# A change to a kernel

A Trainium2 kernel in Tile for eight cores. Each change is traced through the code before it is run; then its result is given, and at the end why.

## The inputs

From the reference program:

~~~python
kernel_name = 'mk_early_fusion_d2_tok_img1024_r4_016a52'
~~~

The reference program's inputs, by name, type and shape, before any split over the cores:

~~~text
x: bfloat16 [32, 3, 96, 96]
txt: bfloat16 [32, 32, 256]
L0_tok_w: bfloat16 [256, 768]
L0_tok_b: bfloat16 [256]
L0_tok_cls_token: bfloat16 [256]
L0_tok_pos: bfloat16 [37, 256]
L0_attn_WQ: bfloat16 [256, 256]
L0_attn_bQ: bfloat16 [256]
L0_attn_WK: bfloat16 [256, 256]
L0_attn_bK: bfloat16 [256]
L0_attn_WV: bfloat16 [256, 256]
L0_attn_bV: bfloat16 [256]
L0_attn_WO: bfloat16 [16, 256]
L0_attn_bO: bfloat16 [256]
L0_ffn_Wr: bfloat16 [256, 8]
L0_ffn_br: bfloat16 [8]
L0_ffn_W1: bfloat16 [8, 256, 512]
L0_ffn_b1: bfloat16 [8, 512]
L0_ffn_W2: bfloat16 [8, 512, 256]
L0_ffn_b2: bfloat16 [8, 256]
L1_attn_c_attn_w: bfloat16 [256, 768]
L1_attn_c_attn_b: bfloat16 [768]
L1_attn_c_proj_w: bfloat16 [256, 256]
L1_attn_c_proj_b: bfloat16 [256]
L1_ffn_w1: bfloat16 [1024, 256]
L1_ffn_conv_w: bfloat16 [1024, 1, 3]
L1_ffn_conv_b: bfloat16 [1024]
L1_ffn_w2: bfloat16 [256, 1024]
~~~

## The kernel

This version passes the check below.

~~~python
from contextlib import ExitStack
import concourse.bass as bass
import concourse.tile as tile
from concourse import mybir
F32 = mybir.dt.float32
BF = mybir.dt.bfloat16
I16 = mybir.dt.int16
ACT = mybir.ActivationFunctionType
ALU = mybir.AluOpType
AX = mybir.AxisListType
PSUM = bass.MemoryType.PSUM
S = 69
NB = 4
G = 2
nb = NB // G
T = nb * S
MAGIC = 12582912.0
CORES = ("core_a", "core_b", "hbm")
def input_shard_spec():
    return {"x": (CORES, None, None, None), "txt": (CORES, None, None)}
def kernel(tc, ins, outs):
    with ExitStack() as st:
        cst = st.enter_context(tc.tile_pool(name="cst", bufs=1))
        wk = st.enter_context(tc.tile_pool(name="wk", bufs=2))
        ps = [st.enter_context(tc.tile_pool(name=f"ps{g}", bufs=8 // G, space=PSUM)) for g in range(G)]
        _body(tc, tc.nc, ins, outs[0], cst, wk, ps)
def _body(tc, nc, ins, out, cst, wk, pss):
    act, dve, pe, pool, sp = nc.scalar, nc.vector, nc.tensor, nc.gpsimd, nc.sync
    n = [0]
    def ct(shape, dt=BF):
        n[0] += 1
        return cst.tile(shape, dt, name=f"c{n[0]}", tag=f"c{n[0]}")
    cur = [0]
    def mm():
        return pss[cur[0]].tile([128, 512], F32, name="mm", tag="mm")
    def mmb():
        return pss[cur[0]].tile([128, 1024], BF, name="mmb", tag="mm")
    def wt(name, shape, dt=F32, bufs=1):
        return wk.tile(shape, dt, name=name, tag=f"{name}{cur[0]}", bufs=bufs)
    def on(g, fn, *a):
        cur[0] = g
        return fn(*a)
    groups = [list(range(g * nb, g * nb + nb)) for g in range(G)]
    act.preload_act_table_set("natural_log_exp_and_others")
    X = cst.tile([48, 24, 96], BF, name="X", tag="X")
    x = ins["x"]
    wtok = ct([128, 2, 768])
    txt = ct([128, 256])
    pos = ct([37, 256])
    va_ = ct([12, 128])
    vb_ = ct([48, 128])
    def xload(eng, b, c):
        eng.dma_start(out=X[16 * c:16 * c + 16, 6 * b:6 * b + 6, :],
                      in_=x[b, c, :, :].rearrange("(r y) w -> y r w", y=16))
    def rows(eng, t, r0, k, off, cnt):
        eng.dma_start(out=t[r0:r0 + cnt, :], in_=ins[k][off:off + 128 * cnt].rearrange("(r f) -> r f", f=128))
    def kp(k):
        return ins[k][:, :].rearrange("(t p) f -> p t f", p=128)
    wnat = ct([128, 2, 3, 256])
    sp.dma_start(out=wtok[:], in_=kp("L0_tok_w"))
    for c in range(3):
        xload(sp, 0, c)
        xload(pool, 2, c)
    for c in range(3):
        xload(sp, 1, c)
        xload(pool, 3, c)
    rows(pool, va_, 0, "L0_tok_b", 0, 2)
    rows(pool, va_, 2, "L0_tok_cls_token", 0, 2)
    sp.dma_start(out=pos[:], in_=ins["L0_tok_pos"][:, :])
    sp.dma_start(out=txt[:], in_=ins["txt"][:, :, :].rearrange("b t d -> (b t) d"))
    rows(sp, va_, 4, "L0_attn_bQ", 0, 2)
    rows(sp, va_, 6, "L0_attn_bK", 0, 2)
    for i, k in enumerate(("WQ", "WK", "WV")):
        sp.dma_start(out=wnat[:, :, i, :], in_=kp("L0_attn_" + k))
    rows(sp, va_, 8, "L0_attn_bV", 0, 2)
    rows(sp, va_, 10, "L0_attn_bO", 0, 2)
    wo = ct([128, 256])
    sp.dma_start(out=wo[:], in_=ins["L0_attn_WO"][:, :].unsqueeze(0).to_broadcast([8, 16, 256]))
    wr = ct([128, 2, 8])
    sp.dma_start(out=wr[:], in_=kp("L0_ffn_Wr"))
    br = ct([1, 8])
    sp.dma_start(out=br[:], in_=ins["L0_ffn_br"][:].rearrange("(o f) -> o f", o=1))
    b2 = ct([8, 256])
    sp.dma_start(out=b2[:], in_=ins["L0_ffn_b2"][:, :])
    sp.dma_start(out=vb_[16:48, :], in_=ins["L0_ffn_b1"][:, :].rearrange("e (c f) -> (e c) f", f=128))
    rows(sp, vb_, 0, "L1_attn_c_attn_b", 0, 6)
    rows(sp, vb_, 6, "L1_attn_c_proj_b", 0, 2)
    rows(sp, vb_, 8, "L1_ffn_conv_b", 0, 8)
    w1n = ct([128, 8, 256])
    sp.dma_start(out=w1n[:], in_=kp("L1_ffn_w1"))
    w2n = ct([128, 2, 1024])
    sp.dma_start(out=w2n[:], in_=kp("L1_ffn_w2"))
    cw = ct([128, 8, 3])
    sp.dma_start(out=cw[:], in_=ins["L1_ffn_conv_w"][:, :, :].rearrange("(t p) o f -> p t (o f)", p=128))
    W1 = ct([128, 8, 2, 512])
    W2 = ct([128, 8, 4, 256])
    wnat1 = ct([128, 2, 3, 256])
    wp1 = ct([128, 2, 256])
    for q in range(4):
        e0 = 2 * q
        sp.dma_start(out=W1[:, e0:e0 + 2].rearrange("p e t f -> p (e t) f"),
                     in_=ins["L0_ffn_W1"][e0:e0 + 2, :, :].rearrange("e (t p) f -> p (e t) f", p=128))
        sp.dma_start(out=W2[:, e0:e0 + 2].rearrange("p e t f -> p (e t) f"),
                     in_=ins["L0_ffn_W2"][e0:e0 + 2, :, :].rearrange("e (t p) f -> p (e t) f", p=128))
    sp.dma_start(out=wnat1[:].rearrange("p t a f -> p t (a f)"), in_=kp("L1_attn_c_attn_w"))
    sp.dma_start(out=wp1[:], in_=kp("L1_attn_c_proj_w"))
    idf = ct([128, 128], F32)
    dve.memset(idf[:], 0.0)
    pool.affine_select(out=idf[:], in_=idf[:], compare_op=ALU.not_equal, fill=1.0, base=0,
                       pattern=[[-1, 128]], channel_multiplier=1)
    idb = ct([128, 128])
    dve.tensor_copy(idb[:], idf[:])
    mean_m = ct([128, 128])
    dve.memset(mean_m[:], 1.0 / 256.0)
    onesf = ct([128, 128], F32)
    dve.memset(onesf[:], 1.0)
    monesf = ct([128, 128], F32)
    dve.memset(monesf[:], -1.0)
    oner = ct([1, S])
    dve.memset(oner[:], 1.0)
    zer = ct([1, 512])
    dve.memset(zer[:], 0.0)
    eps = ct([128, 1], F32)
    dve.memset(eps[:], 1e-5)
    VA = {}
    for l in range(2):
        for b in range(NB):
            v = ct([S, 16, 17])
            dve.memset(v[:, :, 16:17], 1.0)
            VA[l, b] = v
    def padw(src, i, eng):
        d = ct([128, 2, 16, 32])
        dve.memset(d[:], 0.0)
        eng.tensor_copy(d[:, :, :, 0:16], src[:, :, i, :].rearrange("p t (h d) -> p t h d", d=16))
        return d
    wT = cst.tile([48, 2, 16, 128], BF, name="wT", tag="wT")
    for dt in range(2):
        v = wtok[:, dt, :].rearrange("p (cy x) -> p x cy", x=16)
        for r in range(2):
            ps = mmb()
            for px in range(8):
                pe.transpose(ps[0:48, px * 128:px * 128 + 128], v[:, 8 * r + px], idb[:])
            (act.copy if r else dve.tensor_copy)(wT[:, dt, 8 * r:8 * r + 8].rearrange("p a f -> p (a f)"), ps[0:48, :])
    vT = ct([128, 12], F32)
    ps = mmb()
    pe.transpose(ps[:, 0:12], va_[:], idb[0:12, 0:12])
    dve.tensor_copy(vT[:], ps[:, 0:12])
    hT = [ct([128, 2, nb, S], F32) for g in range(G)]
    posb = ct([128, 2, 37], F32)
    for dt in range(2):
        ps = mmb()
        pe.transpose(ps[:, 0:37], pos[:, dt * 128:dt * 128 + 128], idb[0:37, 0:37])
        dve.tensor_scalar(posb[:, dt, 1:37], ps[:, 1:37], vT[:, dt:dt + 1], None, ALU.add)
        dve.tensor_scalar(posb[:, dt, 0:1], ps[:, 0:1], vT[:, 2 + dt:3 + dt], None, ALU.add)
        ps = mmb()
        pe.transpose(ps[:, 0:128], txt[:, dt * 128:dt * 128 + 128], idb[:])
        for g in range(G):
            dve.tensor_copy(hT[g][:, dt, :, 0:1], posb[:, dt, 0:1].unsqueeze(1).to_broadcast([128, nb, 1]))
            act.copy(hT[g][:, dt, :, 37:69], ps[:, 0:128].rearrange("p (b t) -> p b t", b=4)[:, g * nb:g * nb + nb])
    Xv = X[:].rearrange("p r (w s) -> p r w s", s=16)
    for g in range(G):
        cur[0] = g
        for dt in range(2):
            ps = mm()
            w = 36 * nb
            for px in range(16):
                pe.matmul(ps[:, 0:w], lhsT=wT[:, dt, px], rhs=Xv[:, 6 * nb * g:6 * nb * g + 6 * nb, :, px],
                          start=px == 0, stop=px == 15)
            dve.tensor_tensor(hT[g][:, dt, :, 1:37], ps[:, 0:w].rearrange("p (b n) -> p b n", b=nb),
                              posb[:, dt, 1:37].unsqueeze(1).to_broadcast([128, nb, 36]), ALU.add)
    selp = ct([128, 2, 4, 32])
    dve.memset(selp[:], 0.0)
    dve.tensor_copy(selp[:, :, :, 0:16], idb[:].rearrange("p (s i d) -> p s i d", s=2, i=4))
    def padcols(cols, cnt):
        src = ct([128, cnt])
        dve.tensor_copy(src[:], cols)
        d = ct([128, cnt, 2], F32)
        ps = mm()
        for s in range(2):
            pe.matmul(ps[:, s * cnt:s * cnt + cnt], lhsT=selp[:, s].rearrange("p i d -> p (i d)"), rhs=src[:],
                      start=True, stop=True)
        dve.tensor_copy(d[:], ps[:, 0:2 * cnt].rearrange("p (s k) -> p k s", s=2))
        return d
    wpf0 = lambda kt, dt: wo[:, dt * 128:dt * 128 + 128]
    wpf1 = lambda kt, dt: wp1[:, kt, dt * 128:dt * 128 + 128]
    def cvec(wfn, bcols, ocols, oscale):
        vb = ct([128, 2])
        dve.tensor_copy(vb[:], bcols)
        c = ct([128, 2], F32)
        ps = mm()
        for dt in range(2):
            for kt in range(2):
                pe.matmul(ps[:, dt:dt + 1], lhsT=wfn(kt, dt), rhs=vb[:, kt:kt + 1], start=kt == 0, stop=kt == 1)
        dve.scalar_tensor_tensor(c[:], ocols, oscale, ps[:, 0:2], ALU.mult, ALU.add)
        return c
    rsum = ct([S, 2, NB, 16], F32)
    RS = {(l, b): rsum[:, l, b] for l in range(2) for b in range(NB)}
    def layernorm(h):
        hb = wt("hb", [128, 2, T], BF)
        sq = wt("sq", [128, 2, T], BF)
        pool.tensor_copy(hb[:], h)
        act.activation(sq[:], h, ACT.Square)
        ps = mm()
        pm, pq = ps[:, 0:T], ps[:, 256:256 + T]
        for src, p in ((hb, pm), (sq, pq)):
            for kt in range(2):
                pe.matmul(p, lhsT=mean_m[:], rhs=src[:, kt], start=kt == 0, stop=kt == 1)
        m2 = wt("m2", [128, T])
        act.activation(m2[:], pm, ACT.Square)
        var = wt("var", [128, T])
        dve.scalar_tensor_tensor(var[:], m2[:], -1.0, pq, ALU.mult, ALU.add)
        act.activation(var[:], var[:], ACT.Ln, bias=eps[:])
        rs = wt("rs", [128, T], BF)
        act.activation(rs[:], var[:], ACT.Exp, scale=-0.5)
        xc = wt("xc", [128, 2, T], BF)
        dve.tensor_tensor(xc[:], h, pm.unsqueeze(1).to_broadcast([128, 2, T]), ALU.subtract)
        xn = wt("xn", [128, 2, T], BF)
        dve.tensor_tensor(xn[:], xc[:], rs[:].unsqueeze(1).to_broadcast([128, 2, T]), ALU.mult)
        return xn
    def exp_true_max(E, KT, Q1, i, c0, fill):
        sc = mm()
        p0 = 32 * i
        for j in range(4):
            pe.matmul(sc[0:S, j * S:j * S + S], lhsT=Q1[p0:p0 + 32, j, c0:c0 + S],
                      rhs=KT[p0:p0 + 32, j, c0:c0 + S], start=True, stop=True)
        s = wt("safes", [S, 4, S])
        act.activation(s[:].rearrange("p j k -> p (j k)"), sc[0:S, 0:4 * S], ACT.Copy, scale=0.25)
        pool.affine_select(out=s[:], in_=s[:], compare_op=ALU.is_ge, fill=fill, base=0,
                           pattern=[[0, 4], [-1, S]], channel_multiplier=1)
        m = wt("safem", [S, 4])
        dve.tensor_reduce(m[:], s[:], AX.X, ALU.max)
        dve.tensor_tensor(s[:], s[:], m[:].unsqueeze(2).to_broadcast([S, 4, S]), ALU.subtract)
        eb = wt("safee", [S, 4, S], BF)
        act.activation(eb[:], s[:], ACT.Exp)
        ps = mmb()
        for j in range(4):
            pe.transpose(ps[0:S, j * 128:j * 128 + S], eb[:, j], idb[0:S, 0:S])
        dve.tensor_copy(E[:, i], ps[0:S, 0:512].rearrange("p (j q) -> p j q", j=4)[:, :, 0:S])
    def attention(h, l, bs, wq, wk_, bqk, wv, wpf, cv, safe):
        xn = layernorm(h)
        Q1 = wt("Q1", [128, 4, T], BF)
        KT = wt("KT", [128, 4, T], BF)
        for j in range(4):
            for w, dst, r in ((wq, Q1, 0), (wk_, KT, 2)):
                ps = mm()
                for kt in range(2):
                    pe.matmul(ps[:, 0:T], lhsT=w[:, kt, 4 * j:4 * j + 4].rearrange("p h d -> p (h d)"),
                              rhs=xn[:, kt], start=kt == 0, stop=kt == 1)
                bias = bqk[:, r + j // 2, j % 2:j % 2 + 1]
                if r:
                    act.activation(dst[:, j], ps[:, 0:T], ACT.Identity, bias=bias)
                else:
                    dve.tensor_scalar(dst[:, j], ps[:, 0:T], bias, None, ALU.add)
        zT = wt("zT", [128, 2, T], BF)
        for bi, b in enumerate(bs):
            c0 = bi * S
            ps = mm()
            for kt in range(2):
                pe.matmul(ps[0:S, 0:256], lhsT=xn[:, kt, c0:c0 + S], rhs=wv(kt), start=kt == 0, stop=kt == 1)
            va = VA[l, b]
            act.copy(va[:, :, 0:16], ps[0:S, 0:256].rearrange("p (h d) -> p h d", d=16))
            E = wt("E", [S, 4, 4, S], BF, 3)
            for i in range(4):
                if safe:
                    exp_true_max(E, KT, Q1, i, c0, -1e30 if l else -1e5)
                    continue
                sc = mm()
                p0 = 32 * i
                for j in range(4):
                    pe.matmul(sc[0:S, j * S:j * S + S], lhsT=KT[p0:p0 + 32, j, c0:c0 + S],
                              rhs=Q1[p0:p0 + 32, j, c0:c0 + S], start=True, stop=True)
                act.activation(E[:, i].rearrange("p j q -> p (j q)"), sc[0:S, 0:4 * S], ACT.Exp, scale=0.25)
                pool.affine_select(out=E[:, i], in_=E[:, i], compare_op=ALU.is_ge, fill=0.0, base=0,
                                   pattern=[[0, 4], [1, S]], channel_multiplier=-1)
            ps = mm()
            for i in range(4):
                for j in range(4):
                    h16 = 4 * j + i
                    pe.matmul(ps[0:S, h16 * 17:h16 * 17 + 17], lhsT=E[:, i, j, :], rhs=va[:, h16, :],
                              start=True, stop=True)
            av = ps[0:S, 0:272].rearrange("p (h d) -> p h d", d=17)
            r = (wt("safer", [S, 16]) if safe else RS[l, b])[:]
            dve.reciprocal(r, av[:, :, 16])
            zn = wt("zn", [S, 16, 16], BF, 2)
            dve.tensor_tensor(zn[:], av[:, :, 0:16], r.unsqueeze(2).to_broadcast([S, 16, 16]), ALU.mult)
            ps = mmb()
            for kt in range(2):
                pe.transpose(ps[:, kt * 128:kt * 128 + S],
                             zn[:, 8 * kt:8 * kt + 8].rearrange("p h d -> p (h d)"), idb[0:S, 0:S])
            act.copy(zT[:, :, c0:c0 + S], ps[:, 0:256].rearrange("p (k q) -> p k q", k=2)[:, :, 0:S])
        hn = wt("hn", [128, 2, T], F32, 2)
        for dt in range(2):
            ps = mm()
            for kt in range(2):
                pe.matmul(ps[:, 0:T], lhsT=wpf(kt, dt), rhs=zT[:, kt], start=kt == 0, stop=kt == 1)
            dve.scalar_tensor_tensor(hn[:, dt], ps[:, 0:T], cv[:, dt:dt + 1], h[:, dt], ALU.add, ALU.add)
        return hn[:]
    def moe(h, b2c, sel, prio, vB, vBn):
        xn = layernorm(h)
        ps = mm()
        lg = ps[0:S, 0:nb * 8].rearrange("p (b e) -> p b e", e=8)
        for bi in range(nb):
            c0 = bi * S
            pe.matmul(lg[:, bi], lhsT=oner[0:1, :], rhs=br[0:1, :], start=True, stop=False)
            for kt in range(2):
                pe.matmul(lg[:, bi], lhsT=xn[:, kt, c0:c0 + S], rhs=wr[:, kt], start=False, stop=kt == 1)
        def hidden(e, pr):
            ps = mm()
            for k in range(2):
                c = 2 * pr + k
                for kt in range(2):
                    pe.matmul(ps[:, k * T:k * T + T], lhsT=W1[:, e, kt, c * 128:c * 128 + 128], rhs=xn[:, kt],
                              start=kt == 0, stop=kt == 1)
            return ps
        def relu(ps, e, pr):
            hr = wt("hr", [128, 2, T], BF, 6)
            for k in range(2):
                c = 16 + 4 * e + 2 * pr + k
                if pr:
                    dve.tensor_scalar(hr[:, k], ps[:, k * T:k * T + T], vBn[:, c:c + 1], None, ALU.max)
                else:
                    act.activation(hr[:, k], ps[:, k * T:k * T + T], ACT.Relu, bias=vB[:, c:c + 1])
            return hr
        mx = wt("mx", [S, nb])
        dve.tensor_reduce(mx[:], lg, AX.X, ALU.max)
        d = wt("d", [S, nb, 8])
        dve.tensor_tensor(d[:], lg, mx[:].unsqueeze(2).to_broadcast([S, nb, 8]), ALU.subtract)
        ex = wt("ex", [S, nb, 8])
        act.activation(ex[:], d[:], ACT.Exp)
        w = wt("w", [S, nb, 8])
        dve.scalar_tensor_tensor(w[:], d[:], 0.0, prio[:, 0:nb], ALU.is_ge, ALU.mult)
        wm = wt("wm", [S, nb])
        dve.tensor_reduce(wm[:], w[:], AX.X, ALU.max)
        se = wt("se", [S, nb])
        dve.tensor_reduce(se[:], ex[:], AX.X, ALU.add)
        pm = wt("pm", [S, nb])
        dve.reciprocal(pm[:], se[:])
        oh = wt("oh", [S, nb, 8])
        dve.tensor_tensor(oh[:], w[:], wm[:].unsqueeze(2).to_broadcast([S, nb, 8]), ALU.is_equal)
        gt = wt("gt", [S, nb, 8], BF)
        dve.tensor_tensor(gt[:], oh[:], pm[:].unsqueeze(2).to_broadcast([S, nb, 8]), ALU.mult)
        early = {(e, pr): relu(hidden(e, pr), e, pr) for e in range(2) for pr in range(2)}
        ps = mmb()
        for bi in range(nb):
            pe.transpose(ps[0:8, bi * 128:bi * 128 + S], gt[:, bi], idb[0:S, 0:S])
        gT = wt("gT", [8, nb, S], BF)
        act.copy(gT[:], ps[0:8, 0:nb * 128].rearrange("p (b q) -> p b q", b=nb)[:, :, 0:S])
        gTf = gT[:].rearrange("p b q -> p (b q)")
        y = mm()
        yv = y[:, 0:2 * T].rearrange("p (t q) -> p t q", t=2)
        pe.matmul(y[:, 0:2 * T], lhsT=zer[0:1, 0:128], rhs=zer[0:1, 0:2 * T], start=True, stop=False,
                  skip_group_check=True)
        for dt in range(2):
            pe.matmul(yv[:, dt], lhsT=b2c[:, dt * 128:dt * 128 + 128], rhs=gTf, start=False, stop=False,
                      skip_group_check=True)
        gb = wt("gb", [128, 8, T], BF)
        for e in range(0, 8, 2):
            ps = mm()
            for k in range(2):
                pe.matmul(ps[:, k * T:k * T + T], lhsT=sel[:, e + k], rhs=gTf, start=True, stop=True)
            act.copy(gb[:, e:e + 2].rearrange("p e q -> p (e q)"), ps[:, 0:2 * T])
        for e in range(8):
            for pr in range(2):
                hg = wt("hg", [128, 2, T], BF, 4)
                if (e, pr) in early or pr == 0:
                    hr = early[e, pr] if (e, pr) in early else relu(hidden(e, pr), e, pr)
                    (dve if e % 2 else pool).tensor_tensor(
                        hg[:], hr[:], gb[:, e].unsqueeze(1).to_broadcast([128, 2, T]), ALU.mult)
                else:
                    ps = hidden(e, pr)
                    for k in range(2):
                        c = 16 + 4 * e + 2 * pr + k
                        dve.scalar_tensor_tensor(hg[:, k], ps[:, k * T:k * T + T], vBn[:, c:c + 1], gb[:, e],
                                                 ALU.max, ALU.mult)
                for k in range(2):
                    for dt in range(2):
                        pe.matmul(yv[:, dt], lhsT=W2[:, e, 2 * pr + k, dt * 128:dt * 128 + 128], rhs=hg[:, k],
                                  start=False, stop=e == 7 and pr == 1 and k == 1, skip_group_check=True)
        hn = wt("hn", [128, 2, T], F32, 2)
        dve.tensor_tensor(hn[:], yv, h, ALU.add)
        return hn[:]
    def ternary(wn, q):
        wf = wn[:].rearrange("p a f -> p (a f)")
        junk = cst.tile([128, 2304], BF, name="junk", tag="X")[:, 0:2048]
        s = ct([128, 2], F32)
        dve.tensor_scalar(junk, wf, 0.0, 0.0, ALU.max, ALU.add, accum_out=s[:, 0:1])
        dve.tensor_scalar(junk, wf, 0.0, 0.0, ALU.min, ALU.add, accum_out=s[:, 1:2])
        ps = mm()
        for i, m in enumerate((onesf, monesf)):
            pe.matmul(ps[:, 0:1], lhsT=m[:], rhs=s[:, i:i + 1], start=i == 0, stop=i == 1)
        mn = ct([128, 1], F32)
        dve.tensor_scalar(mn[:], ps[:, 0:1], 1.0 / 262144.0, 1e-5, ALU.mult, ALU.max)
        th = ct([128, 2], F32)
        dve.tensor_scalar(th[:, 0:1], mn[:], 0.5, None, ALU.mult)
        dve.tensor_scalar(th[:, 1:2], mn[:], -0.5, None, ALU.mult)
        dve.tensor_scalar(junk, wf, th[:, 1:2], None, ALU.is_lt)
        dve.scalar_tensor_tensor(q, wf, th[:, 0:1], junk, ALU.is_gt, ALU.subtract)
        return mn
    def prep_ffn():
        q = cst.tile([128, 2, 2048], BF, name="q", tag="wT")
        mn1 = ternary(w1n, q[:, 0])
        mn2 = ternary(w2n, q[:, 1])
        w1T = ct([128, 8, 2, 128])
        w2T = ct([128, 8, 2, 128])
        q1v = q[:, 0].rearrange("p (m k d) -> p m k d", m=8, k=2)
        q2v = q[:, 1].rearrange("p (t m d) -> p m t d", t=2, m=8)
        for v, dst in ((q1v, w1T), (q2v, w2T)):
            for r in range(2):
                ps = mmb()
                for i in range(8):
                    m, k = divmod(r * 8 + i, 2)
                    pe.transpose(ps[:, i * 128:i * 128 + 128], v[:, m, k], idb[:])
                (act.copy if r else dve.tensor_copy)(dst[:, 4 * r:4 * r + 4].rearrange("p m k d -> p (m k d)"), ps[:])
        return w1T, w2T, mn1, mn2
    mine = ct([S, NB, 256])
    def ffn1(h, mn1):
        hk = wt("hk", [S, nb, 256])
        st6 = wt("st6", [S, nb, 6])
        mv = wt("mv", [S, nb, 2])
        for bi in range(nb):
            ps = mm()
            for dt in range(2):
                pe.transpose(ps[0:S, dt * 128:dt * 128 + 128], h[:, dt, bi * S:bi * S + S], idf[:])
            act.copy(hk[:, bi], ps[0:S, 0:256])
            dve.bn_stats(st6[:, bi], ps[0:S, 0:256])
            dve.bn_aggr(mv[:, bi], st6[:, bi])
        rs = wt("frs", [S, nb])
        act.activation(rs[:], mv[:, :, 1], ACT.Ln, bias=eps[0:S])
        last = act.activation(rs[:], rs[:], ACT.Exp, scale=-0.5)
        fx = wt("fxn", [S, nb, 256])
        am = wt("am", [S, nb])
        for bi in range(nb):
            dve.tensor_scalar(fx[:, bi], hk[:, bi], mv[:, bi, 0:1], None, ALU.subtract)
        dve.tensor_reduce(am[:], fx[:], AX.X, ALU.max, apply_absolute_value=True)
        am1 = wt("am1", [S, nb])
        dve.tensor_tensor(am1[:], am[:], rs[:], ALU.mult)
        dve.tensor_scalar(am1[:], am1[:], 1e-5, 1.0 / 127.0, ALU.max, ALU.mult)
        ai = wt("ai", [S, nb])
        dve.reciprocal(ai[:], am1[:])
        dve.tensor_tensor(ai[:], ai[:], rs[:], ALU.mult)
        sc = wt("asc", [S, nb])
        dve.tensor_scalar(sc[:], am1[:], mn1[0:S], None, ALU.mult)
        qi = wt("fqi", [S, nb, 256], I16)
        xq = wt("xq", [S, nb, 256], BF)
        xqT = wt("xqT", [128, 2, nb, S], BF)
        for bi in range(nb):
            dve.tensor_scalar(qi[:, bi], hk[:, bi], mv[:, bi, 0:1], ai[:, bi:bi + 1], ALU.subtract, ALU.mult)
            dve.tensor_scalar(xq[:, bi], qi[:, bi], sc[:, bi:bi + 1], None, ALU.mult)
            ps = mmb()
            for kt in range(2):
                pe.transpose(ps[:, kt * 128:kt * 128 + S], xq[:, bi, kt * 128:kt * 128 + 128], idb[0:S, 0:S])
            act.copy(xqT[:, :, bi], ps[:, 0:256].rearrange("p (k q) -> p k q", k=2)[:, :, 0:S])
        return hk, xqT, last
    def ffn2(hk, xqT, last, bs, vB, w1T, w2T, mn2):
        u = wt("u", [128, 8, T], BF)
        for m in range(8):
            ps = mm()
            for kt in range(2):
                pe.matmul(ps[:, 0:T], lhsT=w1T[:, m, kt], rhs=xqT[:, kt].rearrange("p b q -> p (b q)"),
                          start=kt == 0, stop=kt == 1)
            zp = wt("zp", [128, nb, S + 2], BF, 4)
            pool.memset(zp[:, :, 0:S + 2:S + 1], 0.0)
            src = ps[:, 0:T].rearrange("p (b q) -> p b q", b=nb)
            if m % 2:
                act.copy(zp[:, :, 1:S + 1], src)
            else:
                dve.tensor_copy(zp[:, :, 1:S + 1], src)
            ps = mm()
            for j in range(3):
                pe.matmul(ps[:, 0:T], lhsT=dg[:, 3 * m + j], rhs=zp[:, :, j:j + S], start=j == 0, stop=j == 2)
            with tc.issue_after(last.ins):
                act.activation(u[:, m], ps[:, 0:T], ACT.Silu, bias=vB[:, 8 + m:9 + m])
        pb = wt("pb", [128, T], BF)
        dve.tensor_reduce(pb[:], u[:].rearrange("p m t -> p t m"), AX.X, ALU.max, apply_absolute_value=True)
        ps = mmb()
        for bi in range(nb):
            pe.transpose(ps[0:S, bi * 128:bi * 128 + 128], pb[:, bi * S:bi * S + S], idb[:])
        am = wt("bm", [S, nb])
        dve.tensor_reduce(am[:], ps[0:S, 0:nb * 128].rearrange("p (b q) -> p b q", b=nb), AX.X, ALU.max)
        am1 = wt("bm1", [S, nb])
        dve.tensor_scalar(am1[:], am[:], 1e-5, 1.0 / 127.0, ALU.max, ALU.mult)
        ai = wt("bi", [S, nb])
        dve.reciprocal(ai[:], am1[:])
        sc = wt("bsc", [S, nb])
        dve.tensor_scalar(sc[:], am1[:], mn2[0:S], None, ALU.mult)
        di = wt("di", [S, nb, S])
        for bi in range(nb):
            dve.tensor_scalar(di[:, bi], idf[0:S, 0:S], ai[:, bi:bi + 1], None, ALU.mult)
        ps = mm()
        pe.matmul(ps[:, 0:T], lhsT=onesf[0:S, :], rhs=di[:].rearrange("p b q -> p (b q)"), start=True, stop=True)
        qi = wt("qi", [128, 8, T], I16)
        hq = wt("hq", [128, 8, T], BF)
        dve.tensor_tensor(qi[:], u[:], ps[:, 0:T].unsqueeze(1).to_broadcast([128, 8, T]), ALU.mult)
        dve.tensor_copy(hq[:], qi[:])
        for bi, b in enumerate(bs):
            ps = mm()
            for m in range(8):
                pe.matmul(ps[0:S, 0:256], lhsT=hq[:, m, bi * S:bi * S + S],
                          rhs=w2T[:, m].rearrange("p k d -> p (k d)"), start=m == 0, stop=m == 7)
            dve.scalar_tensor_tensor(mine[:, b], ps[0:S, 0:256], sc[:, bi:bi + 1], hk[:, bi], ALU.mult, ALU.add)
    bqk0 = padcols(vT[:, 4:8], 4)
    wq0, wk0 = padw(wnat, 0, dve), padw(wnat, 1, dve)
    cv0 = cvec(wpf0, vT[:, 8:10], vT[:, 10:12], 16.0)
    def layer0(safe):
        return [on(g, attention, hT[g][:].rearrange("p t b q -> p t (b q)"), 0, groups[g], wq0, wk0, bqk0,
                   lambda kt: wnat[:, kt, 2, :], wpf0, cv0, safe) for g in range(G)]
    def layer1(hs, safe):
        return [on(g, attention, hs[g], 1, groups[g], wq1, wk1, bqk1, lambda kt: wnat1[:, kt, 2, :], wpf1, cv1, safe)
                for g in range(G)]
    def ffn(hs):
        mid = [on(g, ffn1, hs[g], ff[2]) for g in range(G)]
        for g in range(G):
            hk, xqT, _ = mid[g]
            on(g, ffn2, hk, xqT, mid[-1][2], groups[g], vB, ff[0], ff[1], ff[3])
    hs = layer0(False)
    vB = ct([128, 48], F32)
    ps = mmb()
    pe.transpose(ps[:, 0:48], vb_[:], idb[0:48, 0:48])
    dve.tensor_copy(vB[:], ps[:, 0:48])
    vBn = ct([128, 48], F32)
    dve.tensor_scalar(vBn[:], vB[:], -1.0, None, ALU.mult)
    bqk1 = padcols(vB[:, 0:4], 4)
    wq1, wk1 = padw(wnat1, 0, dve), padw(wnat1, 1, dve)
    cv1 = cvec(wpf1, vB[:, 4:6], vB[:, 6:8], 1.0)
    bm = ct([128, 144])
    dve.memset(bm[:], 0.0)
    dve.tensor_copy(bm[:, 0:136].rearrange("p (e s) -> p e s", s=17)[:, :, 0:9:8],
                    vB[:, 16:48].rearrange("p (e c) -> p e c", c=4)[:, :, 2:4])
    b2c = ct([8, 256])
    sel = ct([8, 8, 128])
    dve.memset(sel[:], 0.0)
    pool.affine_select(out=sel[:], in_=sel[:], compare_op=ALU.not_equal, fill=1.0, base=0,
                       pattern=[[-1, 8], [0, 128]], channel_multiplier=1)
    dg = ct([128, 24, 128])
    for m in range(8):
        pool.tensor_tensor(dg[:, 3 * m:3 * m + 3], idb[:].unsqueeze(1).to_broadcast([128, 3, 128]),
                           cw[:, m].unsqueeze(2).to_broadcast([128, 3, 128]), ALU.mult)
    prio = ct([S, 4, 8], F32)
    pool.iota(prio[:], pattern=[[0, 4], [-1, 8]], base=8, channel_multiplier=0,
              allow_small_or_imprecise_dtypes=True)
    ps = mm()
    for e in range(8):
        for k in range(2):
            o = 16 * e + 8 * k
            pe.matmul(ps[0:8, 0:256], lhsT=bm[:, o:o + 8], rhs=W2[:, e, 2 + k, :],
                      start=e + k == 0, stop=e + k == 8)
    dve.tensor_tensor(b2c[:], ps[0:8, 0:256], b2[:], ALU.add)
    ff = on(0, prep_ffn)
    hs = [on(g, moe, hs[g], b2c, sel, prio, vB, vBn) for g in range(G)]
    hs = layer1(hs, False)
    okt = ct([S, 128], F32)
    cnt = ct([S, 1], F32)
    rv = rsum[:].rearrange("p l b h -> p (l b h)")
    dve.tensor_scalar(okt[:], rv, 1e-20, None, ALU.is_ge)
    dve.scalar_tensor_tensor(okt[:], rv, 1e20, okt[:], ALU.is_le, ALU.mult)
    dve.tensor_reduce(cnt[:], okt[:], AX.X, ALU.add)
    ps = mm()
    pe.matmul(ps[0:1, 0:1], lhsT=onesf[0:S, 0:1], rhs=cnt[:], start=True, stop=True)
    cnti = ct([1, 1], mybir.dt.int32)
    dve.tensor_copy(cnti[:], ps[0:1, 0:1])
    ffn(hs)
    good = nc.values_load(cnti[0:1, 0:1], min_val=0, max_val=S * 128)
    with tc.If(good < S * 128):
        hs = layer0(True)
        hs = [on(g, moe, hs[g], b2c, sel, prio, vB, vBn) for g in range(G)]
        ffn(layer1(hs, True))
    every = ct([S, 8, NB, 256])
    with tc.collective(replica_groups=[list(range(8))], shared_outs=[every[:]], sems=1) as cc:
        (recv,) = cc.sems
        cc.remote_dma_broadcast_einops(every[:].rearrange("p r b d -> p r (b d)"), mine[:].rearrange("p b d -> p (b d)"),
                                       remote_sem=recv, repeat="R p f -> S p R f")
        cc.wait_inc(recv, 16, acquire=[every[:]])
    o = out[:, :, :].rearrange("n s d -> s n d")
    ev = every[:].rearrange("p r b d -> p (r b) d")
    sp.dma_start(out=o[0:64], in_=ev[0:64])
    act.dma_start(out=o[64:69], in_=ev[64:69])
~~~

## The check

Each version is built for the chip and then run in the instruction-level simulator with its race detector on. The run must end, and the outputs must be finite and agree with the reference within bounds. A version can fail by a data race, a semaphore race, a deadlock, NaN or inf, wrong values, a read of memory that it has not written, or a refusal by the build. The simulator fills memory that was never written with NaN and refuses most reads of bytes that still belong to an earlier tile. Tile gives a tile its slot at its first write; tiles of one tag take their slots in the order in which the code first writes them, while other ready work may be reordered; a deadlock over slots is found when the kernel is built.

## Change 1, to the kernel above

~~~diff
--- before.py
+++ after.py
@@ -22,7 +22,7 @@
     with ExitStack() as st:
         cst = st.enter_context(tc.tile_pool(name="cst", bufs=1))
         wk = st.enter_context(tc.tile_pool(name="wk", bufs=2))
-        ps = [st.enter_context(tc.tile_pool(name=f"ps{g}", bufs=8 // G, space=PSUM)) for g in range(G)]
+        ps = [st.enter_context(tc.tile_pool(name=f"ps{g}", bufs=n, space=PSUM)) for g, n in enumerate((4, 3, 1))]
         _body(tc, tc.nc, ins, outs[0], cst, wk, ps)
 def _body(tc, nc, ins, out, cst, wk, pss):
     act, dve, pe, pool, sp = nc.scalar, nc.vector, nc.tensor, nc.gpsimd, nc.sync
@@ -114,8 +114,6 @@
     dve.memset(mean_m[:], 1.0 / 256.0)
     onesf = ct([128, 128], F32)
     dve.memset(onesf[:], 1.0)
-    monesf = ct([128, 128], F32)
-    dve.memset(monesf[:], -1.0)
     oner = ct([1, S])
     dve.memset(oner[:], 1.0)
     zer = ct([1, 512])
@@ -217,6 +215,7 @@
         xn = wt("xn", [128, 2, T], BF)
         dve.tensor_tensor(xn[:], xc[:], rs[:].unsqueeze(1).to_broadcast([128, 2, T]), ALU.mult)
         return xn
+    exps = []
     def exp_true_max(E, KT, Q1, i, c0, fill):
         sc = mm()
         p0 = 32 * i
@@ -269,7 +268,7 @@
                 for j in range(4):
                     pe.matmul(sc[0:S, j * S:j * S + S], lhsT=KT[p0:p0 + 32, j, c0:c0 + S],
                               rhs=Q1[p0:p0 + 32, j, c0:c0 + S], start=True, stop=True)
-                act.activation(E[:, i].rearrange("p j q -> p (j q)"), sc[0:S, 0:4 * S], ACT.Exp, scale=0.25)
+                exps.append(act.activation(E[:, i].rearrange("p j q -> p (j q)"), sc[0:S, 0:4 * S], ACT.Exp, scale=0.25))
                 pool.affine_select(out=E[:, i], in_=E[:, i], compare_op=ALU.is_ge, fill=0.0, base=0,
                                    pattern=[[0, 4], [1, S]], channel_multiplier=-1)
             ps = mm()
@@ -364,7 +363,7 @@
                 hg = wt("hg", [128, 2, T], BF, 4)
                 if (e, pr) in early or pr == 0:
                     hr = early[e, pr] if (e, pr) in early else relu(hidden(e, pr), e, pr)
-                    (dve if e % 2 else pool).tensor_tensor(
+                    dve.tensor_tensor(
                         hg[:], hr[:], gb[:, e].unsqueeze(1).to_broadcast([128, 2, T]), ALU.mult)
                 else:
                     ps = hidden(e, pr)
@@ -379,27 +378,29 @@
         hn = wt("hn", [128, 2, T], F32, 2)
         dve.tensor_tensor(hn[:], yv, h, ALU.add)
         return hn[:]
-    def ternary(wn, q):
+    def ternary(wn, q, after):
         wf = wn[:].rearrange("p a f -> p (a f)")
         junk = cst.tile([128, 2304], BF, name="junk", tag="X")[:, 0:2048]
         s = ct([128, 2], F32)
-        dve.tensor_scalar(junk, wf, 0.0, 0.0, ALU.max, ALU.add, accum_out=s[:, 0:1])
-        dve.tensor_scalar(junk, wf, 0.0, 0.0, ALU.min, ALU.add, accum_out=s[:, 1:2])
+        with tc.issue_after(after.ins):
+            for i in range(2):
+                w = slice(1024 * i, 1024 * i + 1024)
+                act.activation(junk[:, w], wf[:, w], ACT.Abs, accum_out=s[:, i:i + 1])
         ps = mm()
-        for i, m in enumerate((onesf, monesf)):
-            pe.matmul(ps[:, 0:1], lhsT=m[:], rhs=s[:, i:i + 1], start=i == 0, stop=i == 1)
+        for i in range(2):
+            pe.matmul(ps[:, 0:1], lhsT=onesf[:], rhs=s[:, i:i + 1], start=i == 0, stop=i == 1)
         mn = ct([128, 1], F32)
         dve.tensor_scalar(mn[:], ps[:, 0:1], 1.0 / 262144.0, 1e-5, ALU.mult, ALU.max)
         th = ct([128, 2], F32)
         dve.tensor_scalar(th[:, 0:1], mn[:], 0.5, None, ALU.mult)
         dve.tensor_scalar(th[:, 1:2], mn[:], -0.5, None, ALU.mult)
         dve.tensor_scalar(junk, wf, th[:, 1:2], None, ALU.is_lt)
-        dve.scalar_tensor_tensor(q, wf, th[:, 0:1], junk, ALU.is_gt, ALU.subtract)
+        pool.scalar_tensor_tensor(q, wf, th[:, 0:1], junk, ALU.is_gt, ALU.subtract)
         return mn
-    def prep_ffn():
+    def prep_ffn(after):
         q = cst.tile([128, 2, 2048], BF, name="q", tag="wT")
-        mn1 = ternary(w1n, q[:, 0])
-        mn2 = ternary(w2n, q[:, 1])
+        mn1 = ternary(w1n, q[:, 0], after)
+        mn2 = ternary(w2n, q[:, 1], after)
         w1T = ct([128, 8, 2, 128])
         w2T = ct([128, 8, 2, 128])
         q1v = q[:, 0].rearrange("p (m k d) -> p m k d", m=8, k=2)
@@ -498,6 +499,7 @@
                 pe.matmul(ps[0:S, 0:256], lhsT=hq[:, m, bi * S:bi * S + S],
                           rhs=w2T[:, m].rearrange("p k d -> p (k d)"), start=m == 0, stop=m == 7)
             dve.scalar_tensor_tensor(mine[:, b], ps[0:S, 0:256], sc[:, bi:bi + 1], hk[:, bi], ALU.mult, ALU.add)
+    cur[0] = 2
     bqk0 = padcols(vT[:, 4:8], 4)
     wq0, wk0 = padw(wnat, 0, dve), padw(wnat, 1, dve)
     cv0 = cvec(wpf0, vT[:, 8:10], vT[:, 10:12], 16.0)
@@ -513,6 +515,7 @@
             hk, xqT, _ = mid[g]
             on(g, ffn2, hk, xqT, mid[-1][2], groups[g], vB, ff[0], ff[1], ff[3])
     hs = layer0(False)
+    cur[0] = 2
     vB = ct([128, 48], F32)
     ps = mmb()
     pe.transpose(ps[:, 0:48], vb_[:], idb[0:48, 0:48])
@@ -545,7 +548,7 @@
             pe.matmul(ps[0:8, 0:256], lhsT=bm[:, o:o + 8], rhs=W2[:, e, 2 + k, :],
                       start=e + k == 0, stop=e + k == 8)
     dve.tensor_tensor(b2c[:], ps[0:8, 0:256], b2[:], ALU.add)
-    ff = on(0, prep_ffn)
+    ff = prep_ffn(exps[-1])
     hs = [on(g, moe, hs[g], b2c, sel, prio, vB, vBn) for g in range(G)]
     hs = layer1(hs, False)
     okt = ct([S, 128], F32)
~~~

### Trace

1. The diff, hunk by hunk.
- PSUM pools: two pools of `8 // G` = 4 slots become three, `enumerate((4, 3, 1))`, so `pss[0]`, `pss[1]` and `pss[2]` hold 4, 3 and 1 slots of tag "mm".
- `monesf` and its memset go.
- `exps = []` is new, and the Exp of the non-safe attention loop is appended to it.
- The gated multiply in `moe` runs on `dve` for every `e`.
- `ternary` takes `after`. Two ACT `Abs` passes with `accum_out` replace two DVE passes; both sums use `onesf`; the last quantising instruction moves from `dve` to `pool`. Touched: `junk` (tag "X"), `s`, `q` (tag "wT").
- `prep_ffn(after)` passes it on.
- `cur[0] = 2` is set before `bqk0` and after `layer0(False)`; `on(0, prep_ffn)` becomes `prep_ffn(exps[-1])`.

2. PSUM space. `mm` is 512 × 4 = 2048 bytes and `mmb` is 1024 × 2 = 2048 bytes, one bank each. 4 + 3 + 1 = 8 banks, and the Trainium skill's PSUM page gives 8 per partition. The `n` of the comprehension lives in `kernel`; the list `n = [0]` belongs to `_body`. The space fits exactly.

3. Can the one-slot pool be asked for two live tiles? Its users, in order, are:
- `padcols(vT...)`: one `mm()`, two matmuls, then `dve.tensor_copy(d[:], ...)` is the last reader.
- `cvec`: one `mm()`, four matmuls, one DVE read. `padw` takes none.
- After layer 0: `ps = mmb()` for `vB`, copied once; `padcols`; `cvec`; the `b2c` tile with 16 matmuls, read by `dve.tensor_tensor(b2c[:], ...)`.
- `ternary` twice, one column each, read by the `mn` instruction.
- Four transpose tiles in `prep_ffn`, each with eight transposes and one copy.

Each tile gets its last read before the code writes the next one, and no reader of one needs a later tile of that pool. For instance the `mn` read needs only `ps[:, 0:1]`, so `ps` is released and ternary 2 follows. One slot is slow here but does not block.

4. Does group 1 manage with three slots? In `moe` the order is the layernorm tile, `lg`, four hidden tiles, the `gT` tile, `y`, four `gb` tiles, then twelve hidden tiles. `lg` is done after `dve.tensor_tensor(d[:], lg, ...)`, which needs no later PSUM tile. From there `y` stays live while one hidden tile at a time passes: two slots at least. The early `hr` tiles stand in SBUF (6 buffers, 4 held). In the middle trip `e` = 3, `pr` = 0, `relu(hidden(...))` drains its tile without needing `y` to finish. In the last, `e` = 7, `pr` = 1, `scalar_tensor_tensor` drains it and the `stop` matmul closes `y`. Attention, `exp_true_max`, `ffn1` and `ffn2` each need one tile at a time. Three slots are enough; group 0 keeps four.

5. Where does `cur[0]` stand at each later use? `on` sets 0 or 1 before each layer function. Between the second `cur[0] = 2` and `prep_ffn(exps[-1])` no `on` call occurs, so `prep_ffn` uses `pss[2]`. It makes no `wt` tile, so no tag ending in 2 appears. The count tile after layer 1 falls in `pss[1]`, whose tiles have finite lives. The `If` body calls through `on` only.

6. Is `exps[-1]` the right kind of object, and defined? `layer0(False)` has run: 2 groups × 2 batches × 4 = 16 entries, the last from group 1. `after.ins` is taken of an ACT activation result, the same form as `last.ins` in `ffn2`. The edge puts the Abs passes behind that Exp in ACT's queue. Does the Exp, or anything it needs, rest on `ternary`? Layer 0 needs `wq0`, `wk0`, `bqk0` and `hT`, all earlier. No cycle arises.

7. Tag "X", one slot: `X`, then `junk` of ternary 1, then `junk` of ternary 2. First writer is now the ACT Abs. `X` is released by the patch-embedding matmuls. Junk 2 waits for junk 1's last reader, the `pool.scalar_tensor_tensor`; that needs `th`, from `mn`, from the matmul, from both Abs sums. All of these come before ACT's third Abs, so ACT's in-order queue does not stand in their way. `q` shares "wT", 2 × 16 × 128 = 4096 elements against 2 × 2048; its first writer is now Pool, after `wT`'s matmuls.

8. Are all bytes written before reading? The Abs halves write `junk` columns 0–1023 and 1024–2047; `is_lt` later rewrites all 2048 and Pool reads them. `s[:, 0:1]` and `s[:, 1:2]` come from the two accumulators, in F32. `onesf` is memset earlier. `monesf` has no other user in the printed code. The DVE-to-Pool handoff on `junk` and `th` is a tracked dependency within tiles.

9. Arithmetic. Before: sum of max(w, 0) minus sum of min(w, 0), which equals sum |w|. After: |w| over two halves, both added with `onesf`. The accumulator adds fp32 results before the bf16 store to `junk`, as the skill's ScalarE activation tables page states. 128 × 2048 = 262144 matches the divisor. The quantising formula is unchanged, so `q` stays in {-1, 0, 1}; only the rounding order of the mean moves.

10. Legality. `Abs` is among the filler functions that the skill's ScalarE page puts in every table set. Pool's operands `q`, `wf`, `th` and `junk` are all in SBUF, so the PSUM ban is not met. Whether `scalar_tensor_tensor` builds on Pool is not stated by the Trainium skill, and no printed line shows it; this stays a residual risk rather than a fault.

11. The `moe` move to DVE: `hr` and `gb` are 128-partition SBUF tiles starting at partition 0, `hg` likewise. The odd `e` already used this instruction on DVE. Dependencies through `hg`'s four buffers keep the same readers.

12. Weighing. No fault has been reached. The riskiest new access is ternary 2's Abs write into the single "X" slot, closed by the release after the Pool read of junk 1, whose inputs all precede it on ACT. The forecast is a pass, with Pool's acceptance of the new instruction as the main remaining doubt.

Verdict before the run: it passes the check (chance of passing: 83 in 100).

### Result

The version was refused by the build.

~~~text
ValueError: I-809: Engine Pool is invalid for TensorScalarPtr instruction. Must be DVE. A scalar_tensor_tensor runs only on the Vector engine (DVE), and the compiler refuses the program. Use nc.vector.scalar_tensor_tensor
~~~

## Trying a fix

Step 10 of the trace left open whether `scalar_tensor_tensor` builds on Pool; the message answers that the instruction runs on DVE only. The one line at fault is `pool.scalar_tensor_tensor(q, wf, ...)` in `ternary`. A repair can issue it from `dve`, as the unchanged kernel did.

~~~diff
--- before.py
+++ after.py
@@ -396,5 +396,5 @@
         dve.tensor_scalar(th[:, 1:2], mn[:], -0.5, None, ALU.mult)
         dve.tensor_scalar(junk, wf, th[:, 1:2], None, ALU.is_lt)
-        pool.scalar_tensor_tensor(q, wf, th[:, 0:1], junk, ALU.is_gt, ALU.subtract)
+        dve.scalar_tensor_tensor(q, wf, th[:, 0:1], junk, ALU.is_gt, ALU.subtract)
         return mn
     def prep_ffn(after):
~~~

The patched line is the one of the kernel that passed, and every other `scalar_tensor_tensor` is already on `dve`. It adds no tile, so PSUM stays at 4 + 3 + 1 = 8 banks. The refusal may have hidden a second fault: the ACT `Abs` passes with `accum_out`, the order edge to `exps[-1]`, or a deadlock over the one-slot pool. Counting by hand shows none of them, so a pass is likely. Chance of passing: 85 in 100.

The patched version passed the check.

The run confirms that the engine of this one instruction was the fault, and that the rest of change 1 passes with it; the patched version was not run on a chip. The patch cures the fault for the check. It gives up one part of the change, the move of the last quantising instruction of `ternary` to Pool. No other printed line needs mending, and no run tested the remaining hunks one by one.

## Why change 1 failed

The rule that decides the case is one of instruction and engine, and it comes from the build's message: a `scalar_tensor_tensor` is legal on the Vector engine alone, wherever its operands lie. No order of events or schedule enters. Before change 1 the `dve` prefix on the last line of `ternary` kept it legal.

On a chip. The build refuses this version, so no program exists and nothing reaches a chip.

The trace in hindsight. Step 10 reached the right line and put the right question, but closed it with "this stays a residual risk rather than a fault", and step 12 forecast a pass on that open point. Of Pool's limits, step 10 tested only the PSUM ban; operands in SBUF do not settle whether an instruction may change engine.

The printed code gave a hint short of proof. Besides DMAs, `pool` issues `affine_select`, `tensor_copy`, `tensor_tensor`, `memset` and `iota` in the kernel before the change, while every `scalar_tensor_tensor` there is on `dve`.

Step 12's "No fault has been reached" is therefore false. It also named as the riskiest new access the write of ternary 2's Abs into the "X" slot, which the patched version keeps and which passed.

To carry over. When a change moves an instruction to another engine, check that the instruction itself is allowed there as well as where its operands lie: `scalar_tensor_tensor` runs on the Vector engine only, while `tensor_tensor` on SBUF tiles was accepted on Pool in this kernel.
